# A change to a kernel

A Trainium2 kernel in raw Bass. Each change is traced through the code before it is run; then its result is given, and at the end why.

## The inputs

From the reference program:

~~~python
kernel_name = 'mk_gnn_resnorm_d4_gnn_r16_982e66'
~~~

The reference program's inputs, by name, type and shape:

~~~text
x: float32 [3125, 128]
src: int32 [103125]
dst: int32 [103125]
edge_type_3: int32 [103125]
L0_gnn_W: float32 [3, 128, 128]
L0_gnn_a_src: float32 [3, 128]
L0_gnn_a_dst: float32 [3, 128]
L0_gnn_b: float32 [3, 128]
L1_gnn_g_in: float32 [128]
L1_gnn_be_in: float32 [128]
L1_gnn_w1: float32 [128, 256]
L1_gnn_b1: float32 [256]
L1_gnn_g1: float32 [256]
L1_gnn_be1: float32 [256]
L1_gnn_w2: float32 [256, 128]
L1_gnn_b2: float32 [128]
L1_gnn_g2: float32 [128]
L1_gnn_be2: float32 [128]
L2_gnn_W: float32 [3, 128, 128]
L2_gnn_att_src: float32 [3, 4, 32]
L2_gnn_att_dst: float32 [3, 4, 32]
L2_gnn_bias: float32 [3, 128]
L2_gnn_rel_w: float32 [3]
L3_gnn_wq: float32 [128, 128]
L3_gnn_bq: float32 [128]
L3_gnn_wk: float32 [128, 128]
L3_gnn_bk: float32 [128]
L3_gnn_wv: float32 [128, 128]
L3_gnn_bv: float32 [128]
L3_gnn_wo: float32 [128, 128]
L3_gnn_bo: float32 [128]
L3_gnn_w1: float32 [128, 512]
L3_gnn_b1: float32 [512]
L3_gnn_w2: float32 [512, 128]
L3_gnn_b2: float32 [128]
L3_gnn_g1: float32 [128]
L3_gnn_be1: float32 [128]
L3_gnn_g2: float32 [128]
L3_gnn_be2: float32 [128]
~~~

## The kernel

This version passes the check below. Parts that the changes do not touch are left out, as marked.

~~~python
from contextlib import ExitStack
import concourse.bass as bass
from concourse import mybir
F32 = mybir.dt.float32
F16 = mybir.dt.float16
BF16 = mybir.dt.bfloat16
I32 = mybir.dt.int32
U32 = mybir.dt.uint32
ALU = mybir.AluOpType
ACT = mybir.ActivationFunctionType
AX = mybir.AxisListType
N = 3125
P = 125
NB = N // P
D = 128
PAD = 128
ROWS = 128
E = 103125
CH = P
NCH = E // CH
R = 3
DG = 5
NG = N // DG
GW = R * NB * DG
GE = GW + 1
SUB = 25
NSUB = E // SUB
ROW = CH // SUB
WIN = 2
STAGES = 3
EPS = 1e-5
# ... lines 32 to 39 left out
def phase(body):
# ... lines 41 to 46 left out
@phase
def prepare(nc, K, S):
    HEAD = 112
    CUT = 63
    SPLIT = (slice(0, HEAD), slice(HEAD, P))
    with ExitStack() as ctx:
        sb = lambda name, shape, dt: ctx.enter_context(nc.sbuf_tensor(name, shape, dt))
        ei = sb("ei", [P, 3, NCH], I32)
        ef = K.zT[0:P, 0:3 * NCH].rearrange("p (k c) -> p k c", k=3)
# ... lines 56 to 62 stand in the diff
        gf = sb("gf", [P, DG], F32)
        gb = sb("gb", [P, DG], F32)
# ... lines 65 to 71 stand in the diff
        si = sb("si", [P, NG], I32)
        order = sb("order", [P, NG], F16)
        ki = sb("ki", [P, GE], I32)
        pi = sb("pi", [P, PAD, 2], I32)
# ... lines 76 to 85 stand in the diff
            @block.sync
            def _(sp):
                for h in SPLIT:
                    sp.dma_start(ei[h, 1], K.dst_in.rearrange("(p c) -> p c", p=P)[h]).then_inc(dst_loaded, 16)
                for k, edges in ((0, K.src_in), (2, K.typ_in)):
                    for h in SPLIT:
                        sp.dma_start(ei[h, k], edges.rearrange("(p c) -> p c", p=P)[h]).then_inc(src_loaded, 16)
                sp.dma_start(K.cols[:], K.cols_in).then_inc(consts, 16)
                sp.dma_start(K.wext[:, :, 0:D], K.w_in.rearrange("k f j -> f k j")).then_inc(consts, 16)
                sp.dma_start(K.rows[:], K.rows_in.partition_broadcast(128)).then_inc(consts, 16)
                for h in SPLIT:
                    sp.dma_start(K.x[h], K.x_in.rearrange("(b p) f -> p b f", p=P)[h]).then_inc(consts, 16)
                sp.wait_ge(keys_ready, 2)
                for h in SPLIT:
# ... lines 100 to 106 stand in the diff
                pool.memset(K.ident[:], 0.0).then_inc(cleared, 1)
                pool.memset(K.ident16[:], 0.0).then_inc(cleared, 1)
                pool.memset(K.zeros[:], 0.0).then_inc(made, 1)
                pool.wait_ge(cleared, 2)
                for mat in (K.ident, K.ident16):
                    pool.affine_select(out=mat[:], in_=mat[:], compare_op=ALU.not_equal, fill=1.0, base=0,
                                       pattern=[[-1, 128]], channel_multiplier=1).then_inc(made, 1)
                pool.iota(gi[:], [[P, DG]], channel_multiplier=1).then_inc(iotas, 1)
                pool.iota(ti[:], [[GW, NG]], channel_multiplier=0).then_inc(iotas, 1)
                pool.iota(ki[:], [[1, GE]], channel_multiplier=0).then_inc(iotas, 1)
                pool.iota(pi[:], [[1, PAD], [0, 2]], channel_multiplier=0).then_inc(iotas, 1)
                pool.wait_ge(rows_ready, 1)
                pool.wait_ge(keys_out, 32)
                for j in range(DG):
                    pool.indirect_dma_start(win[:, j].rearrange("p w e k -> p (w e k)"), None,
                                            K.edge_keys[:].rearrange("(n e) -> n e", e=2 * SUB),
                                            bass.IndirectOffsetOnAxis(rows[:, j:j + 1], 0)).then_inc(gathered, 16)
# ... lines 124 to 126 left out
            def _(v):
# ... lines 128 to 130 left out
                v.wait_ge(iotas, 1)
                link(v.tensor_copy(order[:], si[:]))
                v.wait_ge(dst_loaded, 32)
# ... lines 134 to 137 left out
                v.wait_ge(src_loaded, 64)
                v.tensor_copy(ft, ei[:, 2]).then_inc(own, 1)
# ... lines 140 to 144 left out
                v.scalar_tensor_tensor(K.keys[:, :, 0], q[:], -float(P), fs, ALU.mult, ALU.add).then_inc(keys_ready, 1)
                link(v.scalar_tensor_tensor(fd, q5[:], float(GW - DG), fd, ALU.mult, ALU.add))
                link(v.scalar_tensor_tensor(fd, ft, float(NB * DG), fd, ALU.mult, ALU.add))
                v.scalar_tensor_tensor(K.keys[:, :, 1], q[:], float(DG), fd, ALU.mult, ALU.add).then_inc(keys_ready, 1)
                link(v.tensor_reduce(top[:], q5[:].rearrange("p (c e) -> p c e", e=SUB), AX.X, ALU.max))
                for c in range(NCH // SUB):
                    v.tensor_scalar(above[:, c], order[:], top[:, c:c + 1], None, ALU.is_gt).then_inc(compared, 1)
                v.wait_ge(iotas, 5)
# ... lines 153 to 157 left out
                v.wait_ge(made, 3)
                v.wait_ge(counted, 2)
                for n, (c0, c1) in enumerate(((0, CUT), (CUT, P))):
                    v.tensor_tensor(picked[:, c0:c1], K.ps[0:P, 5 + n, 0:(c1 - c0) * DG].rearrange("p (c j) -> p c j", j=DG),
                                    K.ident[0:P, c0:c1].unsqueeze(2).to_broadcast([P, c1 - c0, DG]),
                                    ALU.mult).then_inc(own, 1)
                link.n += 2
                v.wait_ge(own, link.n)
                link(v.tensor_reduce(wlo[:], picked[:].rearrange("p c j -> p j c"), AX.X, ALU.add))
                link(v.tensor_scalar(need[:], wlo[:], float(NSUB - WIN * ROW), None, ALU.min))
                v.tensor_copy(rows[:], need[:]).then_inc(rows_ready, 1)
                v.wait_ge(consts, 80)
                link(v.memset(a[:], 0.0))
                for l in range(3):
                    v.tensor_copy(a[:, l, 0:2], K.cols[:, COL["a"] + 2 * l:COL["a"] + 2 * l + 2]).then_inc(filled, 1)
                for r in range(R):
                    for h in range(4):
                        part = slice(32 * h, 32 * h + 32)
                        for side in range(2):
                            c = COL["att"] + 2 * r + side
                            v.tensor_copy(a[part, 3 + r, 4 * side + h:4 * side + h + 1],
                                          K.cols[part, c:c + 1]).then_inc(filled, 1)
                for n in range(2):
                    v.wait_ge(wturned, 3 * n + 3)
                    v.tensor_copy(wt[:, 3 * n:3 * n + 3], K.ps[:, n, 0:3 * D].rearrange("p (k f) -> p k f", f=D)
                                  ).then_inc(wmoved, 1)
                link(v.tensor_copy(K.relw[:, 0:3], K.rows[:, ROW_RELW:ROW_RELW + 3]))
                link(v.tensor_reduce(m[:, 0:1], K.relw[:, 0:3], AX.X, ALU.max))
                v.tensor_scalar(K.relw[:, 0:3], K.relw[:, 0:3], m[:, 0:1], None, ALU.subtract).then_inc(relw_ready, 1)
                v.wait_ge(relw_exp, 1)
                link(v.tensor_reduce(m[:, 0:1], K.relw[:, 3:6], AX.X, ALU.add))
                link(v.reciprocal(m[:, 1:2], m[:, 0:1]))
                v.tensor_scalar(K.relw[:, 3:6], K.relw[:, 3:6], m[:, 1:2], None, ALU.mult)
# ... lines 191 to 197 stand in the diff
                link(v.tensor_scalar(seen[:], cols, float(GW), None, ALU.is_lt, ALU.add, accum_out=found[:, 0:1]))
                link(v.tensor_scalar(seen[:], cols, 0.0, None, ALU.is_lt, ALU.add, accum_out=found[:, 1:2]))
                v.tensor_tensor(found[:, 2:3], found[:, 0:1], found[:, 1:2], ALU.subtract).then_inc(need_ready, 1)
                for j in range(DG):
                    v.wait_ge(turned, 2 * WIN * (j + 1))
                    got = K.ps[0:P, j, 0:2 * WIN * P].rearrange("p (w k g) -> p w k g", w=WIN, k=2)
                    for k, dst in enumerate((K.window_lo, K.window_col)):
                        v.tensor_copy(dst[:, P * j:P * j + P].rearrange("p g w -> p w g"), got[:, :, k])
# ... lines 206 to 208 left out
            def _(act):
                act.wait_ge(made, 1)
                for tile in (K.stage[:].rearrange("p a r h d -> p (a r h d)"), K.total[:].rearrange("p a h d -> p (a h d)")):
                    tile = tile.rearrange("p (n w) -> p n w", w=320)
                    act.activation(tile, K.zeros[:, 0:320].unsqueeze(1).to_broadcast([ROWS, tile.shape[1], 320]), ACT.Copy)
                act.wait_ge(relw_ready, 1)
                act.activation(K.relw[:, 3:6], K.relw[:, 0:3], ACT.Exp).then_inc(relw_exp, 1)
            @block.tensor
            def _(pe):
                pe.wait_ge(own, 1)
                for c in range(NCH // SUB):
                    pe.wait_ge(compared, c + 1)
                    for n, (c0, c1) in enumerate(((0, CUT), (CUT, P))):
                        ins = pe.matmul(K.ps[0:P, 5 + n, 0:(c1 - c0) * DG], ones[:], above[:, c, c0 * DG:c1 * DG],
                                        start=(c == 0), stop=(c == NCH // SUB - 1))
                        if c == NCH // SUB - 1:
                            ins.then_inc(counted, 1)
                pe.wait_ge(made, 3)
                pe.wait_ge(consts, 80)
                for k in range(6):
                    pe.transpose(K.ps[:, k // 3, (k % 3) * D:(k % 3 + 1) * D], K.wext[:, k, 0:D],
                                 K.ident[:]).then_inc(wturned, 1)
# ... lines 231 to 235 left out
                for j in range(DG):
                    for w in range(WIN):
                        for k in range(2):
                            n = 2 * w + k
                            pe.transpose(K.ps[0:P, j, n * P:(n + 1) * P], win[:, j, w, :, k],
                                         K.ident[0:P, 0:P]).then_inc(turned, 1)
@phase
def count_edges(nc, K, S):
# ... lines 244 to 248 left out
    with ExitStack() as ctx:
        sb = lambda name, shape, dt: ctx.enter_context(nc.sbuf_tensor(name, shape, dt))
# ... lines 251 to 254 left out
        (hot, counted, taken, summed, stored, diag, wide_hot, wide_used, moved) = (
            S("count_" + n) for n in ("hot", "counted", "taken", "summed", "stored", "diag",
                                      "wide_hot", "wide_used", "moved"))
        with nc.Block() as block:
            @block.gpsimd
            def _(pool):
                with pool.Fori(0, NB) as i:
                    pool.wait_ge(moved, 5 * i + 7)
                    for own in [stage[0:P, bass.ds(i % STAGES, 1), r, bass.ds(i, 1), 0:P] for r in range(R)] + \
                            [total[0:P, bass.ds(i % 2, 1), bass.ds(i, 1), 0:P]]:
                        own = own.rearrange("p a h d -> p (a h) d")
                        pool.tensor_tensor(own, own, K.ident16[0:P, 0:P].unsqueeze(1), ALU.add).then_inc(diag, 1)
# ... lines 267 to 345 left out
            def _(act):
# ... lines 347 to 358 left out
                with act.Fori(0, NB) as i:
                    act.wait_ge(stored, 64 * i + 64)
                    for b in range(P // DG):
                        act.wait_ge(counted, i * (P // DG) + b + 1 + OHS)
                        dst = stage[0:P, bass.ds(i % STAGES, 1), :, :, DG * b:DG * (b + 1)]
# ... lines 364 to 370 left out
            def _(sp):
                sp.sem_inc(stored, 64 * STAGES)
                with sp.Fori(0, NB) as i:
                    sp.wait_ge(diag, 4 * i + 4)
                    sp.wait_ge(stored, 64 * i + 64 * STAGES)
                    for r in range(R):
                        sp.dma_start(K.counts[r, :, bass.ds(i, 1)].rearrange("p a h d -> p (a h d)"),
                                     stage[:, bass.ds(i % STAGES, 1), r].rearrange("p a h d -> p (a h d)")).then_inc(stored, 16)
                    sp.dma_start(K.counts_all[:, bass.ds(i, 1)].rearrange("p a h d -> p (a h d)"),
                                 total[:, bass.ds(i % 2, 1)].rearrange("p a h d -> p (a h d)")).then_inc(stored, 16)
                sp.wait_ge(stored, 64 * NB + 64 * STAGES)
@phase
def turn_to_columns(nc, K, S, tag, src, dst):
    turned = S(tag + "_turned")
    with nc.Block() as block:
        @block.tensor
        def _(pe):
            for k in range(NB):
                pe.transpose(K.ps[:, k // 4, (k % 4) * P:(k % 4 + 1) * P], src[0:P, k, 0:D],
                             K.ident[0:P, 0:P]).then_inc(turned, 1)
# ... lines 391 to 396 left out
        def _(v):
            for bank in range(0, 7, 2):
                out, got = move(v, bank)
                v.tensor_copy(out, got)
        @block.scalar
        def _(act):
            for bank in range(1, 7, 2):
                out, got = move(act, bank)
                act.activation(out, got, ACT.Copy)
@phase
def turn_to_rows(nc, K, S, tag, src, dst, residual=None):
    turned = S(tag + "_turned")
    with nc.Block() as block:
        @block.tensor
        def _(pe):
            for k in range(NB):
                pe.transpose(K.ps[0:P, k // 4, (k % 4) * D:(k % 4 + 1) * D], src[:, k * P:(k + 1) * P],
                             K.ident[:]).then_inc(turned, 1)
        @block.vector
        def _(v):
            for bank in range(7):
                v.wait_ge(turned, min(4 * bank + 4, NB))
                n = min(4, NB - 4 * bank)
                out = dst[0:P, 4 * bank:4 * bank + n, 0:D]
                got = K.ps[0:P, bank, 0:n * D].rearrange("p (b f) -> p b f", f=D)
                if residual is None:
                    v.tensor_copy(out, got)
                else:
                    v.tensor_tensor(out, got, residual[0:P, 4 * bank:4 * bank + n, 0:D], ALU.add)
@phase
def batch_norm(nc, K, S, tag, z, out, g=None, b=None, relu=False, rows=None, bias=None):
    with ExitStack() as ctx:
        sb = lambda name, shape, dt: ctx.enter_context(nc.sbuf_tensor(tag + name, shape, dt))
        st = sb("st", [D, 7, 6], F32)
        mv = sb("mv", [D, 2], F32)
        sc = sb("sc", [D, 2], F32)
        own, rstd, turned, filled_v, filled_a = (S(tag + "_" + n) for n in
                                                 ("own", "rstd", "turned", "filledv", "filleda"))
        with nc.Block() as block:
            def bank(eng, m):
                eng.wait_ge(turned, min(4 * m + 4, NB))
                w = min(500, N - 500 * m)
                return z[:, 500 * m:500 * m + w], K.ps[:, m, 0:w]
            if rows is not None:
                @block.tensor
                def _(pe):
                    for k in range(NB):
                        pe.transpose(K.ps[:, k // 4, (k % 4) * P:(k % 4 + 1) * P], rows[0:P, k, 0:D],
                                     K.ident[0:P, 0:P]).then_inc(turned, 1)
            @block.vector
            def _(v):
                link = Chain(v, own)
                for m in range(7):
                    if rows is not None and m % 2 == 0:
                        dst, got = bank(v, m)
                        v.tensor_scalar(dst, got, 1.0 if bias is None else bias, None,
                                        ALU.mult if bias is None else ALU.add).then_inc(filled_v, 1)
# ... lines 454 to 460 left out
                v.wait_ge(rstd, 1)
# ... lines 462 to 472 left out
            def _(act):
                if rows is not None:
                    for m in range(1, 7, 2):
                        dst, got = bank(act, m)
                        act.activation(dst, got, ACT.Identity, bias=0.0 if bias is None else bias).then_inc(filled_a, 1)
                act.wait_ge(own, 3)
                act.activation(mv[:, 1:2], mv[:, 1:2], ACT.Sqrt).then_inc(rstd, 1)
                act.wait_ge(own, 5 + (g is not None) + (b is not None))
# ... lines 481 to 517 stand in the diff
    with ExitStack() as ctx:
        sb = lambda name, shape, dt: ctx.enter_context(nc.sbuf_tensor(tag + name, shape, dt))
        hx = sb("hx", [P, NB, D + 8], F32)
        val = sb("val", [P, NB, H, 2, F], F32)
        adr = sb("adr", [H, NB, PAD], F32)
        gmax = sb("gmax", [P, 2, H + 1], F32)
        piece = sb("piece", [P, 5], F32)
        asg = sb("asg", [P, NB, H], F32)
        u = sb("u", [P, 4, NB, H], F32)
# ... lines 527 to 529 left out
        (proj, projv, adp, adt, adz, adst, own, mx, mxr, asr, ur, tr, part, rest, vals_ready) = (
            S(tag + "_" + n) for n in ("proj", "projv", "adp", "adt", "adz", "adst", "own", "mx", "mxr", "asr",
                                       "ur", "tr", "part", "rest", "vals"))
        W = D + 2 * H
        sign = 1.0 if H == 1 else -1.0
        parts = T.mv[:, :, 0:4 * H * F].rearrange("p b (h c f) -> p b h c f", h=H, c=2)
        with nc.Block() as block:
            @block.tensor
            def _(pe):
                for b in range(NB):
                    if b >= 7:
                        pe.wait_ge(projv, b - 6)
                    pe.matmul(K.ps[0:P, b % 7, 0:W], K.zT[:, P * b:P * b + P], K.wext[:, k, 0:W],
                              start=True, stop=True).then_inc(proj, 1)
                for m in range(7):
                    w = min(500, N - 500 * m)
                    pe.wait_ge(projv, (NB - 1 - m) // 7 * 7 + m + 1)
                    pe.matmul(K.ps[0:H, m, 0:w], K.wext[:, k, D + H:D + 2 * H], K.zT[:, 500 * m:500 * m + w],
                              start=True, stop=True).then_inc(adp, 1)
            @block.scalar
            def _(act):
                for b in range(NB):
                    act.wait_ge(proj, b + 1)
                    act.activation(hx[:, b, 0:W], K.ps[0:P, b % 7, 0:W], ACT.Copy).then_inc(projv, 1)
                act.wait_ge(asr, 1)
                act.activation(u[:, 0], asg[:], ACT.Exp).then_inc(ur, 1)
                act.activation(u[:, 1], asg[:], ACT.Exp, scale=0.2).then_inc(ur, 1)
                act.wait_ge(adz, 1)
                for m in range(7):
                    n = min(4, NB - 4 * m)
                    act.wait_ge(adp, m + 1)
                    act.activation(adr[:, 4 * m:4 * m + n, 0:P],
                                   K.ps[0:H, m, 0:n * P].rearrange("p (b c) -> p b c", c=P), ACT.Copy).then_inc(adt, 1)
                act.wait_ge(tr, 2)
                act.activation(T.c[:], tm[:], ACT.Exp).then_inc(ur, 1)
                for p in range(2):
                    for q in range(5):
                        act.wait_ge(rest if p else vals_ready, q + 1)
                        act.activation(parts[:, 5 * q:5 * q + 5, :, p],
                                       val[:, 5 * q:5 * q + 5].rearrange("p b h a f -> p b h (a f)"),
                                       ACT.Copy).then_inc(part, 1)
            @block.gpsimd
            def _(pool):
                pool.memset(adr[:], 0.0).then_inc(adz, 1)
                pool.wait_ge(mx, 2)
                pool.partition_all_reduce(gmax[:, 1], gmax[:, 0], P, bass.bass_isa.ReduceOp.max).then_inc(mxr, 1)
            @block.sync
            def _(sp):
                for c in range(5):
                    sp.dma_start(T.ct[:, c], counts[:, 0:5, 5 * c:5 * c + 5]).then_inc(T.landed[c], 16)
                sp.wait_ge(adt, 7)
                sp.dma_start(K.ad_rows[0:H], adr[:]).then_inc(adst, 16)
                sp.wait_ge(adst, 16)
                sp.sem_inc(T.ad_landed, 16)
                sp.dma_start(T.ad[:, 0].rearrange("p h d -> p (h d)"),
                             K.ad_rows[0:H, 0:5].rearrange("h b d -> h (b d)").partition_broadcast(P)
                             ).then_inc(T.ad_landed, 16)
# ... lines 587 to 633 left out
def attention_one(nc, K, S, tag, counts, F, T, degree=False):
    AHEAD = 3
    with ExitStack() as ctx:
        sb = lambda name, shape, dt: ctx.enter_context(nc.sbuf_tensor(tag + name, shape, dt))
        ct, ad, landed, ad_landed = T.ct, T.ad[:, :, 0], T.landed, T.ad_landed
# ... lines 639 to 662 left out
        with nc.Block() as block:
            @block.sync
            def _(sp):
                with sp.Fori(1, 5) as g:
                    slot, first = sp.snap(g % 2), sp.snap(5 * g)
                    made, had = sp.snap(25 * g + 1), sp.snap(16 * g + 16)
# ... lines 669 to 678 left out
            def _(act):
# ... lines 680 to 685 left out
                def drain(g, b):
# ... lines 687 to 689 left out
                    act.activation(tmp[:, b], K.ps[0:P, b, 0:F], ACT.Copy,
                                   scale=T.c[:, bass.ds(5 * g + b, 1), 0, 0]).then_inc(half, 1)
# ... lines 692 to 736 left out
def attention_heads(nc, K, S, tag, counts, H, F, T):
    AHEAD = 3
    HF = H * F
    by_act = lambda s: list(range(2 if s % 8 == 7 else 1, H))
    masks = [sum(len(by_act(i)) for i in range(s)) for s in range(NB + 1)]
    with ExitStack() as ctx:
        sb = lambda name, shape, dt: ctx.enter_context(nc.sbuf_tensor(tag + name, shape, dt))
        ct, ad, landed, ad_landed = T.ct, T.ad, T.landed, T.ad_landed
# ... lines 745 to 747 left out
        (masked, used, full, scaled, drained, mready, turns) = (
            S(tag + "_" + n) for n in ("masked", "used", "full", "scaled", "drained", "mready", "turns"))
        with nc.Block() as block:
            @block.sync
            def _(sp):
                with sp.Fori(1, 5) as g:
                    slot, first = sp.snap(g % 2), sp.snap(5 * g)
                    made, had = sp.snap(25 * g + 1), sp.snap(16 * g + 16)
# ... lines 756 to 765 left out
            def _(act):
                with act.Fori(0, 5) as g:
                    for s in range(NB):
                        act.wait_ge(ad_landed, 16 * g + 32)
                        act.wait_ge(masked, 25 * g + s + 1)
                        act.sem_inc(turns, 1)
                        for n, h in enumerate(by_act(s)):
                            act.activation(msk[:, s % 5, n], ad[:, bass.ds(g % 2, 1), h]
                                           .rearrange("p a (b d) -> p (a b) d", d=PAD),
                                           ACT.Sigmoid, bias=T.thr[:, 1, s, h:h + 1],
                                           scale=-STEEP).then_inc(mready, 1)
            @block.vector
            def _(v):
# ... lines 779 to 792 left out
                def drain(g):
                    for b in range(6):
# ... lines 795 to 803 left out
                        if b > 0:
                            v.wait_ge(drained, 5 * g + b + 5)
                            t4 = tmp[:, (b - 1) % 2].rearrange("p (h a f) -> p h a f", h=H, a=2)
# ... lines 807 to 848 left out
def gat_normalise(nc, K, S, tag, num, top, z, degree):
    with ExitStack() as ctx:
        rden = ctx.enter_context(nc.sbuf_tensor(tag + "rden", [P, NB], F32))
        own, root = S(tag + "_own"), S(tag + "_root")
# ... lines 853 to 866 left out
            def _(act):
                if degree:
                    act.wait_ge(own, 2)
                    act.activation(K.dinv[:], K.dinv[:], ACT.Sqrt).then_inc(root, 1)
@phase
def relation_sum(nc, K, S, tag, num, top, r):
    with ExitStack() as ctx:
        sb = lambda name, shape, dt: ctx.enter_context(nc.sbuf_tensor(tag + name, shape, dt))
        rden = sb("rden", [P, NB, 4], F32)
        own = S(tag + "_own")
        with nc.Block() as block:
            @block.vector
            def _(v):
# ... lines 880 to 887 left out
                if r == 0:
                    bias = K.rows[0:P, 0:D]
# ... lines 890 to 895 left out
def split_parts(nc, K, S, tag, val, parts, span, first, scale=None):
    ready, part, rest, own, greatest, known, scaling = (S(tag + "_" + n) for n in (
# ... lines 898 to 903 left out
            def _(sp):
                for dst, src, landed in first:
                    sp.dma_start(dst, src).then_inc(landed, 16)
# ... lines 907 to 924 left out
            def _(pool):
                pool.wait_ge(greatest, 1)
                pool.partition_all_reduce(m[:, 1:2], m[:, 0:1], P, bass.bass_isa.ReduceOp.max).then_inc(known, 1)
            @block.scalar
            def _(act):
                act.wait_ge(scaling, 1)
                for q in range(5):
                    s = slice(5 * q, 5 * q + 5)
                    act.activation(parts[:, s, 0, 0:D], val[:, s], ACT.Copy, scale=factor[:]).then_inc(part, 1)
                for q in range(5):
                    s = slice(5 * q, 5 * q + 5)
                    act.wait_ge(rest, q + 1)
                    act.activation(parts[:, s, 1, 0:D], val[:, s], ACT.Copy)
# ... lines 938 to 942 left out
        def _(sp):
            with sp.Fori(1, 5) as g:
                for c in range(5):
                    sp.wait_ge(used, 5 * g + c + 1)
                    sp.dma_start(ct[:, c], K.counts_all[:, bass.ds(5 * g, 5), 5 * c:5 * c + 5]).then_inc(landed[c], 16)
# ... lines 948 to 965 left out
        def _(v):
            v.sem_inc(drained, 5)
            with v.Fori(0, 5) as g:
                for b in range(5):
                    if b < 4:
                        v.wait_ge(full, 4 * g + b + 1)
                    else:
                        v.wait_ge(used, 5 * g + 10)
                    v.tensor_scalar(dst[:, bass.ds(5 * g + b, 1)].rearrange("p a f -> p (a f)"), K.ps[0:P, b, 0:D],
                                    K.dinv[:, bass.ds(5 * g + b, 1)], span, ALU.mult, ALU.mult).then_inc(drained, 1)
@phase
def attend_to_keys(nc, K, S, tag, ct, landed, parts, span, qkv, att):
    W = D + 1
# ... lines 979 to 983 left out
        sb = lambda name, shape, dt: ctx.enter_context(nc.sbuf_tensor(tag + name, shape, dt))
# ... lines 985 to 990 left out
        (turned, moved, used, drained, cleared, own, mult, red, centred, exped, turns) = (S(tag + "_" + n) for n in (
            "turned", "moved", "used", "drained", "cleared", "own", "mult", "red", "centred", "exped", "turns"))
# ... lines 993 to 995 left out
            def _(sp):
                with sp.Fori(1, 5) as c:
                    for g in range(5):
                        sp.wait_ge(turned, 25 * c + 5 * g + 5)
                        sp.dma_start(ct[:, g], K.counts_all[:, 5 * g:5 * g + 5, bass.ds(5 * c, 5)]).then_inc(landed[g], 16)
# ... lines 1001 to 1100 left out
def linear_columns(nc, K, S, tag, outs):
# ... lines 1102 to 1104 left out
    with nc.Block() as block:
        @block.tensor
        def _(pe):
            for n, ((dst, terms, bias, func, add), m) in enumerate(steps):
                if n >= 8:
                    a = on_act[n - 8]
                    pe.wait_ge(taken_a if a else taken_v, sum(x == a for x in on_act[:n - 7]))
                w = min(500, N - 500 * m)
                for i, (wt, src) in enumerate(terms):
                    ins = pe.matmul(K.ps[:, n % 8, 0:w], wt, src[:, 500 * m:500 * m + w], start=(i == 0),
                                    stop=(i == len(terms) - 1))
                ins.then_inc(done, 1)
        @block.scalar
        def _(act):
            for n, ((dst, terms, bias, func, add), m) in enumerate(steps):
                if on_act[n]:
                    w = min(500, N - 500 * m)
                    act.wait_ge(done, n + 1)
                    act.activation(dst[:, 500 * m:500 * m + w], K.ps[:, n % 8, 0:w], func or ACT.Identity,
                                   bias=bias).then_inc(taken_a, 1)
        @block.vector
        def _(v):
            for n, ((dst, terms, bias, func, add), m) in enumerate(steps):
                if not on_act[n]:
                    w = min(500, N - 500 * m)
                    s = slice(500 * m, 500 * m + w)
                    v.wait_ge(done, n + 1)
                    if add is None:
                        v.tensor_scalar(dst[:, s], K.ps[:, n % 8, 0:w], bias, None, ALU.add).then_inc(taken_v, 1)
                    else:
                        v.scalar_tensor_tensor(dst[:, s], K.ps[:, n % 8, 0:w], bias, add[:, s], ALU.add,
                                               ALU.add).then_inc(taken_v, 1)
@phase
def linear_rows(nc, K, S, tag, terms, W, dst, bias=None):
    done, taken = S(tag + "_done"), S(tag + "_taken")
    with nc.Block() as block:
        @block.tensor
        def _(pe):
            for b in range(NB):
                if b >= 8:
                    pe.wait_ge(taken, b - 7)
                for i, (src, wt) in enumerate(terms):
                    ins = pe.matmul(K.ps[0:P, b % 8, 0:W], src[:, P * b:P * b + P], wt, start=(i == 0),
                                    stop=(i == len(terms) - 1))
                ins.then_inc(done, 1)
        @block.vector
        def _(v):
            for b in range(NB):
                v.wait_ge(done, b + 1)
                if bias is None:
# ... lines 1155 to 1169 stand in the diff
COLS = [("a", 6), ("att", 6), ("b0", 3), ("g_in", 1), ("be_in", 1), ("b1", 2), ("g1", 2), ("be1", 2), ("b2", 1),
        ("g2", 1), ("be2", 1), ("bo", 1), ("fb1", 4), ("fb2", 1), ("fg1", 1), ("fbe1", 1), ("fg2", 1), ("fbe2", 1)]
COL, NCOL = {}, 0
for _name, _n in COLS:
    COL[_name] = NCOL
    NCOL += _n
ROW_RELW = 3 * D
ROW_QKV = 3 * D + 3
NROW = ROW_QKV + 3 * D
class Names:
    pass
def build(nc, args, out):
    K, T = Names(), Names()
    K.src_in, K.dst_in, K.typ_in = (args[n] for n in ("src", "dst", "typ"))
    K.x_in, K.w_in, K.cols_in, K.rows_in = (args[n] for n in ("x_in", "w_in", "cols_in", "rows_in"))
    K.w1_in, K.w2_in, K.wq_in, K.wk_in = (args[n] for n in ("w1_in", "w2_in", "wq_in", "wk_in"))
    K.wv_in, K.wo_in, K.fw1_in, K.fw2_in = (args[n] for n in ("wv_in", "wo_in", "fw1_in", "fw2_in"))
    with ExitStack() as ctx:
        sb = lambda name, shape, dt: ctx.enter_context(nc.sbuf_tensor(name, shape, dt))
        S = lambda name: ctx.enter_context(nc.semaphore(name))
        col = lambda name, i=0: K.cols[:, COL[name] + i:COL[name] + i + 1]
        K.ps = ctx.enter_context(nc.psum_tensor("ps", [128, 8, 512], F32))
        K.counts = nc.dram_tensor("counts", [R, ROWS, NB, NB, PAD], F16)
        K.counts_all = nc.dram_tensor("counts_all", [ROWS, NB, NB, PAD], F16)
        K.edge_keys = nc.dram_tensor("edge_keys", [2 * E], F32)
        K.ad_rows = nc.dram_tensor("ad_rows", [4, NB, PAD], F32)
        K.x = sb("x", [P, NB, D], F32)
        K.zT = sb("zT", [D, N], F32)
        K.wext = sb("wext", [D, 6, D + 8], F32)
# ... lines 1199 to 1204 stand in the diff
        K.dinv = sb("dinv", [P, NB], F32)
        K.dinv2 = sb("dinv2", [P, NB], F32)
        with nc.cleanup_on_exit():
            with ExitStack() as c2:
                sb2 = lambda name, shape, dt: c2.enter_context(nc.sbuf_tensor(name, shape, dt))
                K.keys = sb2("keys", [P, NCH, 2], F32)
                K.group_base = sb2("group_base", [P, NG], F32)
                K.iota_col = sb2("iota_col", [P, GE], F16)
                K.iota_pair = sb2("iota_pair", [P, PAD, WIN], F16)
                K.window_lo = sb2("window_lo", [P, NG, WIN], F16)
                K.window_col = sb2("window_col", [P, NG, WIN], F32)
                K.wide = sb2("wide", [1, 1], I32)
                K.stage = sb2("stage", [ROWS, STAGES, R, NB, PAD], F16)
# ... lines 1218 to 1220 left out
        def gat(tag, k, H, F, counts, finish, degree=False):
            with ExitStack() as c3:
                sb3 = lambda name, shape, dt: c3.enter_context(nc.sbuf_tensor(tag + name, shape, dt))
# ... lines 1224 to 1229 left out
                T.landed = [nc.alloc_semaphore(f"{tag}_landed{c}") for c in range(5)]
                T.ad_landed = nc.alloc_semaphore(tag + "_ad_landed")
                scores(nc, K, tag + "s", k, counts, H, F, T)
                T.num = sb3("num", [P, NB, H, F], F32)
# ... lines 1234 to 1236 left out
                    attention_heads(nc, K, tag + "a", counts, H, F, T)
                finish()
        turn_to_columns(nc, K, "t0", K.x, K.zT)
        for l in range(3):
            tag = f"g{l}"
            def finish():
                gat_normalise(nc, K, tag + "n", T.num, T.top, K.z, l == 0)
            with nc.cleanup_on_exit(), nc.sbuf_tensor(tag + "z", [P, NB, D], F32) as K.z:
# ... lines 1245 to 1252 stand in the diff
        with nc.cleanup_on_exit(), ExitStack() as c2:
            sb2 = lambda name, shape, dt: c2.enter_context(nc.sbuf_tensor(name, shape, dt))
            z = sb2("z1", [P, NB, D], F32)
            parts = sb2("parts1", [P, NB, 2, D], F16)
# ... lines 1257 to 1267 stand in the diff
            gather_in(nc, K, "c1", ct, landed, parts, span[:], z)
            turn_to_columns(nc, K, "t2", z, K.zT)
            linear_columns(nc, K, "l1", [(wide[:, j], [(w1[:, j], K.zT)], col("b1", j), None, None) for j in range(2)])
            for j in range(2):
                batch_norm(nc, K, f"b2{j}", wide[:, j], wide[:, j], col("g1", j), col("be1", j), relu=True)
            linear_rows(nc, K, "l2", [(wide[:, j], w2[:, j]) for j in range(2)], D, z)
            landed, first = counts_by_destination("c2", ct)
# ... lines 1275 to 1299 stand in the diff
                        landed = [nc.alloc_semaphore(f"c3_landed{g}") for g in range(5)]
                        first = [(ct[:, g], K.counts_all[:, 5 * g:5 * g + 5, 0:5], landed[g]) for g in range(5)]
                        key_values(nc, K, qkv, ks, parts)
                        split_parts(nc, K, "p3", ks[:], parts, span[:], first)
# ... lines 1304 to 1316 stand in the diff
                linear_columns(nc, K, "l5", [(hid[:, j], [(fw1[:, j], K.zT)], col("fb1", j), ACT.Gelu, None)
# ... lines 1318 to 1331 stand in the diff
        @block.vector
        def _(v):
            v.tensor_copy(ks[:, :, 0:D], qkv[:, :, D:2 * D])
        @block.gpsimd
        def _(pool):
            pool.memset(parts[:, :, 0, D:D + 1], 1.0)
            pool.memset(parts[:, :, 1, D:D + 1], 0.0)
def kernel(**inputs):
# ... lines 1340 to 1354 left out
    cols = [i[k].reshape(-1, D) for k in (
# ... lines 1356 to 1369 left out
~~~

## The check

Each version is built for the chip and then run in the instruction-level simulator with its race detector on. The run must end, and the outputs must be finite and agree with the reference within bounds. A version can fail by a data race, a semaphore race, a deadlock, NaN or inf, wrong values, a read of memory that it has not written, or a refusal by the build. The simulator fills memory that was never written with NaN and refuses most reads of bytes that still belong to an earlier tile. The race detector takes semaphore waits and drains, with what follows from them, as order. Queue order serves between TensorE's matmuls and transposes, except in the row-tile case below; on another engine it does not order a compute instruction's write after an earlier compute instruction's read, whatever the distance. It also counts as data races, when nothing orders them, two engines on one PSUM bank and 32-partition quadrant, reads included; two matmuls from different row tiles of one tiling mode into one bank and quadrant; and two Pool instructions in which different Q7 cores both read or both write the same 16 partitions, the cores being counted from each operand's start partition. A wait on an engine's compute instruction covers its earlier compute instructions. Most reads of SBUF or PSUM bytes last written under another tensor's name are refused, padding included.

## Change 1, to the kernel above

~~~diff
--- before.py
+++ after.py
@@ -56,7 +56,8 @@
         q = sb("q", [P, NCH], F32)
         q5 = sb("q5", [P, NCH], F32)
         top = sb("subtop", [P, NCH // SUB], F32)
-        above = sb("above", [P, NCH // SUB, NG], F16)
+        shared_room = sb("above", [P, 10313], F32)
+        above = shared_room[:].bitcast(F16)[:, 0:NCH // SUB * NG].rearrange("p (c g) -> p c g", c=NCH // SUB)
         ones = sb("ones16", [P, P], F16)
         picked = sb("picked", [P, P, DG], F32)
         gi = sb("gi", [P, DG], I32)
@@ -65,7 +66,7 @@
         wlo = sb("wlo", [P, DG], F32)
         need = sb("need", [P, DG], F32)
         rows = sb("rows_of", [P, DG], U32)
-        win = sb("win", [P, DG, WIN, CH, 2], F32)
+        win = shared_room[:, 0:DG * WIN * CH * 2].rearrange("p (j w e k) -> p j w e k", j=DG, w=WIN, e=CH)
         seen = sb("seen", [P, DG, WIN * CH], F16)
         found = sb("found", [P, 4], F32)
         ti = sb("ti", [P, NG], I32)
@@ -76,10 +77,10 @@
         wt = sb("wt", [D, 6, D], F32)
         a = sb("a", [D, 6, 8], F32)
         m = sb("relm", [128, 2], F32)
-        (dst_loaded, src_loaded, consts, cleared, made, iotas, own, keys_ready, keys_out, compared, counted,
+        (dst_loaded, src_loaded, weights, consts, cleared, made, iotas, own, keys_ready, keys_out, compared, counted,
          shared, need_ready, rows_ready, gathered, based, turned, filled, wturned, wmoved, scored,
          relw_ready, relw_exp) = (S("prep_" + n) for n in
-            ("dstin", "srcin", "consts", "cleared", "made", "iotas", "own", "keysr", "keyso", "compared",
+            ("dstin", "srcin", "weights", "consts", "cleared", "made", "iotas", "own", "keysr", "keyso", "compared",
              "counted", "shared", "need", "rowsr", "gath", "based", "turned", "filled", "wturned",
              "wmoved", "scored", "relwr", "relwexp"))
         with nc.Block() as block:
@@ -100,7 +101,14 @@
                     sp.dma_start(K.edge_keys[:].rearrange("(p c) -> p c", p=P)[h],
                                  K.keys[h].rearrange("p c k -> p (c k)")).then_inc(keys_out, 16)
                 sp.wait_ge(keys_out, 32)
+                for dst, src in ((K.w1[:], K.w1_in.rearrange("f (j o) -> f j o", j=2)),
+                                 (K.w2[:], K.w2_in.rearrange("(j f) o -> f j o", j=2)),
+                                 (K.wqkv[:, 0:D], K.wq_in), (K.wqkv[:, D:2 * D], K.wk_in), (K.wqkv[:, 2 * D:3 * D], K.wv_in),
+                                 (K.wo[:], K.wo_in), (K.fw1[:], K.fw1_in.rearrange("f (j o) -> f j o", j=4)),
+                                 (K.fw2[:], K.fw2_in.rearrange("(j f) o -> f j o", j=4))):
+                    sp.dma_start(dst, src).then_inc(weights, 16)
                 sp.wait_ge(consts, 80)
+                sp.wait_ge(weights, 128)
             @block.gpsimd
             def _(pool):
                 pool.iota(si[:], [[1, P], [P, DG]], channel_multiplier=0).then_inc(iotas, 1)
@@ -191,7 +199,7 @@
                 v.wait_ge(scored, 6)
                 v.tensor_copy(K.wext[:, :, D:D + 8], K.ps[:, 7, 0:48].rearrange("p (k a) -> p k a", a=8))
                 v.wait_ge(gathered, 16 * DG)
-                cols = win[:].rearrange("p j w e k -> p j (w e) k")[:, :, :, 1]
+                cols = win.rearrange("p j w e k -> p j (w e) k")[:, :, :, 1]
                 ins = v.tensor_tensor(cols, cols, gb[:].unsqueeze(2).to_broadcast([P, DG, WIN * CH]), ALU.subtract)
                 ins.then_inc(based, 1)
                 v.wait_ge(based, 1)
@@ -481,37 +489,99 @@
                 act.activation(out[:, 1700:N], z[:, 1700:N], ACT.Relu if relu else ACT.Identity,
                                bias=sc[:, 1:2], scale=sc[:, 0:1])
 @phase
-def layer_norm(nc, K, S, tag, x):
-    BY_ACT = 11
+def rows_norm(nc, K, S, tag, x, cols=None, dst=None, store=None):
+    PIECES = ((0, 12), (12, 20), (20, NB))
+    by_act = lambda k: k < 12 or k in (13, 15, 17, 19, 21, 24)
+    bank = lambda k: (k // 4, k % 4)
     with ExitStack() as ctx:
         sb = lambda name, shape, dt: ctx.enter_context(nc.sbuf_tensor(tag + name, shape, dt))
         st = sb("st", [P, NB, 6], F32)
         mv = sb("mv", [P, NB, 2], F32)
         shift = sb("shift", [P, NB], F32)
-        own, rstd = S(tag + "_own"), S(tag + "_rstd")
+        summed, own, known, rstd, scaled, by_a, by_v, turned, stored = (S(tag + "_" + n) for n in (
+            "summed", "own", "known", "rstd", "scaled", "bya", "byv", "turned", "stored"))
+        raw = x if cols is None else None
+        read = lambda k: x[:, k] if cols is None else K.ps[0:P, k // 4, k % 4 * D:(k % 4 + 1) * D]
+        done_a = lambda k: sum(by_act(i) for i in range(k))
+        banks = lambda p: range(PIECES[p][0] // 4, (PIECES[p][1] + 3) // 4)
+        moved_by_act = lambda m: m % 2 == 1
         with nc.Block() as block:
+            @block.tensor
+            def _(pe):
+                if cols is not None:
+                    for k in range(NB):
+                        out = K.ps[0:P, k // 4, k % 4 * D:(k % 4 + 1) * D]
+                        pe.matmul(out, cols[:, k * P:(k + 1) * P], K.ident[:], start=True, stop=False)
+                        pe.matmul(out, K.ident[0:P, 0:P], x[:, k], start=False, stop=True).then_inc(summed, 1)
+                if dst is not None:
+                    for k0, k1 in PIECES:
+                        pe.wait_ge(by_a, done_a(k1))
+                        pe.wait_ge(by_v, k1 - done_a(k1))
+                        for k in range(k0, k1):
+                            pe.transpose(K.ps[:, k // 4, k % 4 * P:(k % 4 + 1) * P], x[:, k], K.ident[0:P, 0:P]
+                                         ).then_inc(turned, 1)
+            def column_move(m):
+                w = min(4 * P, N - 4 * P * m)
+                return dst[:, 4 * P * m:4 * P * m + w], K.ps[:, m, 0:w]
             @block.vector
             def _(v):
                 link = Chain(v, own)
-                for k in range(NB):
-                    ins = v.bn_stats(st[:, k], x[:, k])
-                link(ins)
-                for k in range(NB):
-                    ins = v.bn_aggr(mv[:, k], st[:, k])
-                link(ins)
-                link(v.tensor_scalar(mv[:, :, 1], mv[:, :, 1], EPS, None, ALU.add))
-                v.wait_ge(rstd, 1)
-                link(v.reciprocal(mv[:, :, 1], mv[:, :, 1]))
-                v.scalar_tensor_tensor(shift[:], mv[:, :, 0], -1.0, mv[:, :, 1], ALU.mult, ALU.mult).then_inc(own, 1)
-                for k in range(BY_ACT, NB):
-                    v.tensor_scalar(x[:, k], x[:, k], mv[:, k, 0:1], mv[:, k, 1:2], ALU.subtract, ALU.mult)
+                def statistics(p):
+                    k0, k1 = PIECES[p]
+                    for k in range(k0, k1):
+                        if cols is not None:
+                            v.wait_ge(summed, k + 1)
+                        ins = v.bn_stats(st[:, k], read(k))
+                    link(ins)
+                    for k in range(k0, k1):
+                        ins = v.bn_aggr(mv[:, k], st[:, k])
+                    link(ins)
+                    v.tensor_scalar(mv[:, k0:k1, 1], mv[:, k0:k1, 1], EPS, None, ALU.add).then_inc(known, 1)
+                def scale(p):
+                    k0, k1 = PIECES[p]
+                    v.wait_ge(rstd, p + 1)
+                    link(v.reciprocal(mv[:, k0:k1, 1], mv[:, k0:k1, 1]))
+                    v.scalar_tensor_tensor(shift[:, k0:k1], mv[:, k0:k1, 0], -1.0, mv[:, k0:k1, 1], ALU.mult,
+                                           ALU.mult).then_inc(scaled, 1)
+                    for k in range(k0, k1):
+                        if not by_act(k):
+                            v.tensor_scalar(x[:, k], read(k), mv[:, k, 0:1], mv[:, k, 1:2], ALU.subtract,
+                                            ALU.mult).then_inc(by_v, 1)
+                statistics(0)
+                for p in range(3):
+                    if p < 2:
+                        statistics(p + 1)
+                    scale(p)
+                if dst is not None:
+                    for m in range(7):
+                        if not moved_by_act(m):
+                            v.wait_ge(turned, min(4 * m + 4, NB))
+                            v.tensor_copy(*column_move(m))
             @block.scalar
             def _(act):
-                act.wait_ge(own, 3)
-                act.activation(mv[:, :, 1], mv[:, :, 1], ACT.Sqrt).then_inc(rstd, 1)
-                act.wait_ge(own, 5)
-                for k in range(BY_ACT):
-                    act.activation(x[:, k], x[:, k], ACT.Identity, bias=shift[:, k:k + 1], scale=mv[:, k, 1:2])
+                for p, (k0, k1) in enumerate(PIECES):
+                    act.wait_ge(known, p + 1)
+                    act.activation(mv[:, k0:k1, 1], mv[:, k0:k1, 1], ACT.Sqrt).then_inc(rstd, 1)
+                    act.wait_ge(scaled, p + 1)
+                    for k in range(k0, k1):
+                        if by_act(k):
+                            act.activation(x[:, k], read(k), ACT.Identity, bias=shift[:, k:k + 1],
+                                           scale=mv[:, k, 1:2]).then_inc(by_a, 1)
+                if dst is not None:
+                    for m in range(7):
+                        if moved_by_act(m):
+                            act.wait_ge(turned, min(4 * m + 4, NB))
+                            act.activation(*column_move(m), ACT.Copy)
+            if store is not None:
+                @block.sync
+                def _(sp):
+                    rows = store.rearrange("(b p) f -> p b f", p=P)
+                    for k0, k1 in PIECES:
+                        sp.wait_ge(by_a, done_a(k1))
+                        sp.wait_ge(by_v, k1 - done_a(k1))
+                        for h in (slice(0, 112), slice(112, P)):
+                            sp.dma_start(rows[h, k0:k1], x[h, k0:k1]).then_inc(stored, 16)
+                    sp.wait_ge(stored, 32 * len(PIECES))
 @phase
 def scores(nc, K, S, tag, k, counts, H, F, T):
     FH = D // H
@@ -1155,15 +1225,6 @@
                     v.tensor_copy(dst[:, b, 0:W], K.ps[0:P, b % 8, 0:W]).then_inc(taken, 1)
                 else:
                     v.tensor_tensor(dst[:, b, 0:W], K.ps[0:P, b % 8, 0:W], bias, ALU.add).then_inc(taken, 1)
-@phase
-def load(nc, K, S, tag, pairs):
-    landed = S(tag + "_landed")
-    with nc.Block() as block:
-        @block.sync
-        def _(sp):
-            for dst, src in pairs:
-                sp.dma_start(dst, src).then_inc(landed, 16)
-            sp.wait_ge(landed, 16 * len(pairs))
 STEEP = 1.0e8
 TOP = 16384.0
 TINY = 1e-30
@@ -1199,6 +1260,12 @@
         K.cols = sb("cols", [D, NCOL], F32)
         K.rows = sb("rows", [128, NROW], F32)
         K.relw = sb("relw", [128, 6], F32)
+        K.w1 = sb("w1", [D, 2, D], F32)
+        K.w2 = sb("w2", [D, 2, D], F32)
+        K.wqkv = sb("wqkv", [D, 3 * D], F32)
+        K.wo = sb("wo", [D, D], F32)
+        K.fw1 = sb("fw1", [D, 4, D], F32)
+        K.fw2 = sb("fw2", [D, 4, D], F32)
         K.ident = sb("ident", [128, 128], F32)
         K.ident16 = sb("ident16", [128, 128], F16)
         K.zeros = sb("zeros", [ROWS, 512], BF16)
@@ -1245,8 +1312,7 @@
                 gat(tag, l, 1, D + 2, K.counts_all, finish, degree=(l == 0))
                 batch_norm(nc, K, tag + "b", K.zT, K.zT, relu=True, rows=K.z, bias=col("b0", l))
         with nc.cleanup_on_exit():
-            turn_to_rows(nc, K, "r0", K.zT, K.x, residual=K.x)
-            layer_norm(nc, K, "ln0", K.x)
+            rows_norm(nc, K, "ln0", K.x, cols=K.zT, dst=K.zT)
         def counts_by_destination(tag, ct):
             landed = [nc.alloc_semaphore(f"{tag}_landed{c}") for c in range(5)]
             return landed, [(ct[:, c], K.counts_all[:, 0:5, 5 * c:5 * c + 5], landed[c]) for c in range(5)]
@@ -1257,11 +1323,8 @@
             span = sb2("span1", [P, 1], F32)
             ct = sb2("ct1", [ROWS, 5, 5, 5, PAD], F16)
             wide = sb2("wide1", [D, 2, N], F32)
-            w1 = sb2("w1", [D, 2, D], F32)
-            w2 = sb2("w2", [D, 2, D], F32)
-            load(nc, K, "w1", [(w1[:], K.w1_in.rearrange("f (j o) -> f j o", j=2)),
-                                  (w2[:], K.w2_in.rearrange("(j f) o -> f j o", j=2))])
-            batch_norm(nc, K, "b1", K.zT, K.zT, col("g_in"), col("be_in"), rows=K.x)
+            w1, w2 = K.w1, K.w2
+            batch_norm(nc, K, "b1", K.zT, K.zT, col("g_in"), col("be_in"))
             turn_to_rows(nc, K, "r1", K.zT, z)
             landed, first = counts_by_destination("c1", ct)
             split_parts(nc, K, "p1", z[:], parts, span[:], first, scale=K.dinv)
@@ -1275,25 +1338,20 @@
             split_parts(nc, K, "p2", z[:], parts, span[:], first, scale=K.dinv)
             gather_in(nc, K, "c2", ct, landed, parts, span[:], z)
             batch_norm(nc, K, "b3", K.zT, K.zT, col("g2"), col("be2"), relu=True, rows=z, bias=col("b2"))
-            turn_to_rows(nc, K, "r2", K.zT, K.x, residual=K.x)
-            layer_norm(nc, K, "ln1", K.x)
-        turn_to_columns(nc, K, "t4", K.x, K.zT)
+            rows_norm(nc, K, "ln1", K.x, cols=K.zT, dst=K.zT)
         for r in range(R):
             tag = f"r{r}"
             with nc.cleanup_on_exit():
                 gat(tag, 3 + r, 4, 33, K.counts[r], lambda: relation_sum(nc, K, tag + "n", T.num, T.top, r))
-        layer_norm(nc, K, "ln2", K.x)
-        turn_to_columns(nc, K, "t5", K.x, K.zT)
+        rows_norm(nc, K, "ln2", K.x, dst=K.zT)
         with ExitStack() as c2:
             sb2 = lambda name, shape, dt: c2.enter_context(nc.sbuf_tensor(name, shape, dt))
             att = sb2("att3", [P, NB, D], F32)
             with ExitStack() as c3:
                 sb3 = lambda name, shape, dt: c3.enter_context(nc.sbuf_tensor(name, shape, dt))
-                wqkv = sb3("wqkv", [D, 3 * D], F32)
                 qkv = sb3("qkv", [P, NB, 3 * D], F32)
                 ks = sb3("ks", [P, NB, D], F32)
-                load(nc, K, "wqkv", [(wqkv[:, i * D:(i + 1) * D], w) for i, w in enumerate((K.wq_in, K.wk_in, K.wv_in))])
-                linear_rows(nc, K, "l3", [(K.zT, wqkv[:])], 3 * D, qkv, K.rows[0:P, ROW_QKV:NROW])
+                linear_rows(nc, K, "l3", [(K.zT, K.wqkv[:])], 3 * D, qkv, K.rows[0:P, ROW_QKV:NROW])
                 with nc.sbuf_tensor("parts3", [P, NB, 2, D + 1], F16) as parts, \
                         nc.sbuf_tensor("span3", [P, 1], F32) as span:
                     with nc.sbuf_tensor("ct3", [ROWS, 5, 5, 5, PAD], F16) as ct:
@@ -1304,13 +1362,9 @@
                         attend_to_keys(nc, K, "c3", ct, landed, parts, span[:], qkv, att)
             with ExitStack() as c3:
                 sb3 = lambda name, shape, dt: c3.enter_context(nc.sbuf_tensor(name, shape, dt))
-                wo = sb3("wo", [D, D], F32)
-                fw1 = sb3("fw1", [D, 4, D], F32)
-                fw2 = sb3("fw2", [D, 4, D], F32)
+                wo, fw1, fw2 = K.wo, K.fw1, K.fw2
                 aT = sb3("aT", [D, N], F32)
                 hid = sb3("hid", [D, 4, N], F32)
-                load(nc, K, "ffw", [(wo[:], K.wo_in), (fw1[:], K.fw1_in.rearrange("f (j o) -> f j o", j=4)),
-                                       (fw2[:], K.fw2_in.rearrange("(j f) o -> f j o", j=4))])
                 turn_to_columns(nc, K, "t6", att, aT)
                 linear_columns(nc, K, "l4", [(K.zT, [(wo[:], aT)], col("bo"), None, K.zT)])
                 batch_norm(nc, K, "b4", K.zT, K.zT, col("fg1"), col("fbe1"))
@@ -1318,14 +1372,7 @@
                                                 for j in range(4)])
                 linear_columns(nc, K, "l6", [(K.zT, [(fw2[:, j], hid[:, j]) for j in range(4)], col("fb2"), None, K.zT)])
                 batch_norm(nc, K, "b5", K.zT, K.zT, col("fg2"), col("fbe2"))
-                turn_to_rows(nc, K, "r3", K.zT, K.x, residual=K.x)
-                layer_norm(nc, K, "ln3", K.x)
-        stored = S("out_stored")
-        with nc.Block() as block:
-            @block.sync
-            def _(sp):
-                sp.dma_start(out.rearrange("(b p) f -> p b f", p=P), K.x[:]).then_inc(stored, 16)
-                sp.wait_ge(stored, 16)
+                rows_norm(nc, K, "ln3", K.x, cols=K.zT, store=out)
 @phase
 def key_values(nc, K, S, qkv, ks, parts):
     with nc.Block() as block:
~~~

### Trace

1. The hunks, in order.
 - prepare: `above` and `win` become views of one SBUF tensor `shared_room` [P, 10313] F32.
 - prepare: one semaphore, `weights`, is added to the tuple.
 - prepare, sync queue: eight weight loads and `sp.wait_ge(weights, 128)`.
 - prepare, vector: `win[:]` becomes `win`.
 - `layer_norm` becomes `rows_norm`, with PE sums into PSUM banks 0 to 6, three pieces, transposes back, optional store; semaphores summed, own, known, rstd, scaled, bya, byv, turned, stored.
 - `load` is removed, and K.w1, K.w2, K.wqkv, K.wo, K.fw1, K.fw2 become persistent.
 - The callers drop `turn_to_rows`, `turn_to_columns`, `load` and the final store block.

2. Sizes of the shared room. `above` needs 33 * 625 = 20625 F16 elements, and 10313 F32 words hold 20626. `win` needs 5 * 2 * 125 * 2 = 2500 F32 words, at words 0 to 2499. Both fit. Both views carry one tensor name, so the rule on another tensor's name is not touched.

3. Can the gathers into `win` overwrite `above` while PE still reads it? The last matmul of each half increments `counted`. Vector does `v.wait_ge(counted, 2)` before `picked`, and `rows_ready` is raised by the later `v.tensor_copy(rows[:], need[:])`. Pool does `pool.wait_ge(rows_ready, 1)` before the first indirect DMA. That chain orders the PE reads and also the vector writes of `above` before the DMA. The overlay is closed by the `rows_ready` wait.

4. The names and the new loads. The tuple has 24 variables and 24 names, with "weights" third in both. The loads are w1, w2, wq, wk, wv, wo, fw1, fw2: eight, at 16 each, 128. The wait is for the full 128, so all the data has landed before the block ends. Each load fills its tensor completely; wqkv is filled by three column ranges of 128. The removed `load` phases thus lose no wait that their readers need.

5. Space. The persistent growth is 1024 + 1024 + 1536 + 512 + 2048 + 2048 = 8192 bytes per partition. prepare gives back 10000 bytes for `win` less 2 for rounding, so its peak falls. The totals of the attention phases cannot be formed, since allocations there are left out. The printed parts of the last attention come to roughly 42000 + 12800 + 38400 + 12800 + 12900 + 32000 = 150900 bytes, well under 208 KiB, before its own locals.

6. The arithmetic of `rows_norm` with cols. For k = 0, `pe.matmul(out, cols[:, 0:125], K.ident[:], start=True, stop=False)` gives a [125, 128] transpose of zT; the second matmul, with lhsT ident [125, 125] and rhs `x[:, 0]`, adds the residual. Four groups share a bank, and each start clears the bits of that bank. Does that spoil an earlier group? Group k has finished before group k+1 starts, and only bits are cleared, so the data stays. The values are right.

7. Semaphore counts. done_a(12) = 12, done_a(20) = 16, done_a(25) = 18. PE waits by_a 12, 16, 18 and by_v 0, 4, 7; vector makes 12, 14, 16, 18, 20, 22, 23, which is 4 then 7. The order statistics(0), statistics(1), scale(0) needs rstd 1, which ACT gives after known 1. No cycle is found. The transposes overwrite a bank only after its normalisations, and each zT move waits for a transpose queued behind all the sum matmuls. This part closes.

8. Does the vector read of a sum meet PE in the same bank? For k = 0 vector runs `v.wait_ge(summed, k + 1)`, value 1, then `v.bn_stats(st[:, k], read(k))` on bank 0, columns 0 to 127, quadrants 0 to 3. PE raises summed to 1 with its second matmul and goes straight on to k = 1, whose `out` is bank 0, columns 128 to 255, same quadrants. PE has no wait in this loop, and vector waits only for 1. Nothing orders the k = 1 matmuls against the read of k = 0. The same holds at k = 13 in bank 3, where PE goes on to 14. Only k = 3, 7, ..., 23 and 24 end a bank. The Trainium skill's PSUM page says two engines on one bank and quadrant collide even at disjoint columns, so the differing columns do not help. Elsewhere `turn_to_rows`, for one, waits for `min(4 * bank + 4, NB)`, a whole bank.

9. A second place of the same kind: in piece 1, scale(1) has vector reading k = 12, 14 from bank 3 while ACT reads k = 13, 15 from bank 3. Both start after `scaled` 2, with no wait between them. Reads against reads count too. Piece 2 repeats it in bank 5, with ACT on 21 and vector on 20, 22, 23.

10. The later calls. "ln2" has no cols, so its statistics and scaling read SBUF `x`, and only its transposes and the column moves after them use PSUM. "ln3" stores each piece after by_a and by_v cover it, and waits stored 96 = 32 * 3. `batch_norm` "b1" without rows reads zT, which ln0 wrote through dst. These hold.

11. Weighing. The riskiest reuse in prepare is ordered, and values and counts agree. The bank sharing in "ln0" is unordered on every schedule: PE writing k = 1 against vector reading k = 0 in bank 0, and then ACT against vector in bank 3. The race detector should report this at the first `rows_norm`. What remains open is a refusal for space in a phase whose allocations are left out, which is less likely.

Verdict before the run: it fails with a data race (chance of passing: 4 in 100).

### Result

The version failed with a data race.

~~~text
PsumBankConflict: PSUM bank conflict (core 0): DVE READ(ps) and the earlier PE WRITE(ps) both use PSUM bank 0, partitions 0-31, and nothing orders them: the earlier instruction is PE instruction #9883 and engine DVE is only synchronized with PE instructions through #9877.
Prior Instruction I-10745 :  PE Matmult out=[dt.float32@ps_set+384:[[4096, 125], [1, 128]]] in=[dt.float32@x_set+384:[[3200, 125], [1, 128]], dt.float32@ident_set:[[128, 125], [1, 125]]] start_tensor_calc=False stop_tensor_calc=True tile_size=(128, 128) tile_position=(0, 0)  update:S[ln0_summed]++1
Current Instruction I-10822 : DVE BNStats wait:S[ln0_summed]>=1 out=[dt.float32@ln0st_set:[[150, 125], [1, 6]]] in=[dt.float32@ps_set:[[4096, 125], [1, 128]]] 
~~~

## Trying a fix

Step 8 found this fault: the message's DVE BNStats on bank 0 waits for `ln0_summed` 1, while the PE write at offset 384, the k = 3 sum, is unordered. Statistics need whole-bank waits. Step 9's ACT and vector sharing of banks 3 and 5 needs a split by bank.

~~~diff
--- before.py
+++ after.py
@@ -492,5 +492,5 @@
 def rows_norm(nc, K, S, tag, x, cols=None, dst=None, store=None):
     PIECES = ((0, 12), (12, 20), (20, NB))
-    by_act = lambda k: k < 12 or k in (13, 15, 17, 19, 21, 24)
+    by_act = lambda k: k // 4 not in (3, 5)
     bank = lambda k: (k // 4, k % 4)
     with ExitStack() as ctx:
@@ -531,5 +531,5 @@
                     for k in range(k0, k1):
                         if cols is not None:
-                            v.wait_ge(summed, k + 1)
+                            v.wait_ge(summed, min(k // 4 * 4 + 4, NB))
                         ins = v.bn_stats(st[:, k], read(k))
                     link(ins)
~~~

Every statistics read now follows all sums of its bank, and PE goes on only to other banks. During scaling vector owns banks 3 and 5, ACT the rest. The derived counts become by_a 12, 16, 17 and by_v 0, 4, 8, matching the increments, with no cycle. No space is added. A fault in a later phase that this one hid remains possible, but the printed callers look consistent, so passing is likely. Chance of passing: 88 in 100.

The patched version passed the check.

The run confirms that both edits together satisfy the race detector and that no later phase hid another fault; neither edit was tested alone, and the patched version was not run on a chip. The patch cures the fault. It gives up vector's statistics on one column group while PE sums the next into the same bank, and the sharing of banks 3, 4 and 5 between ACT and vector. No other printed place needs mending.

## Why change 1 failed

The deciding rule is that accesses of two engines to one bank and quadrant must be ordered, whatever the columns, reads against reads included. The check states the rule by bank and quadrant, the message applies it to bank 0, and the Trainium skill's PSUM page reports a collision error and wrong data on trn2, so on a chip the same overlap could end in both; this kernel was not run on one. Before the change, `turn_to_rows` waited for `min(4 * bank + 4, NB)` and `layer_norm` read SBUF.

The trace in hindsight. The forecast of a data race was right, and step 8 decided it; the message names the k = 3 matmul where the step took k = 1, and both are unordered. Step 9's second fault is real by the code, but the failing run stopped before it. Its list leaves out bank 4, where vector has 16 and 18 and ACT 17 and 19; the text of the fix names only banks 3 and 5 too, though its new split also covers bank 4. Step 10 says that the later calls hold without noting that "ln1" and "ln3" also take cols, so the faults of steps 8 and 9 stand in them too. The patched version mends them in the shared `rows_norm`. Step 5 rested partly on left-out allocations; the failing version built and reached the simulator, which settles its open doubt about space. The patched version leaves the shared room, the weight loads and the sums of steps 2 to 6 unchanged, so they meet the check.

To carry over. When a change makes an engine read matmul results directly from PSUM, check that every PE write to the same bank and quadrant, not just to the columns read, is ordered with the read: either the reader waits for the write, or PE waits for the read before it writes. Check too that work split between ScalarE and VectorE either keeps to different banks or quadrants or has a wait between the two engines.
